# A change to a kernel

A Trainium2 kernel in raw Bass. Each change is traced through the code before it is run; then its result is given, and at the end why.

## The inputs

The reference program's inputs, by name, type and shape:

~~~text
x: float32 [50000, 128]
src: int32 [25000]
dst: int32 [25000]
edge_type_200: int32 [25000]
L0_gnn_rel_embed: float32 [200, 128]
L0_gnn_W_r1: float32 [128, 128]
L0_gnn_W_sl1: float32 [128, 128]
L0_gnn_W_el1: float32 [128, 128]
L0_gnn_W_r2: float32 [128, 128]
L0_gnn_W_sl2: float32 [128, 128]
L0_gnn_W_el2: float32 [128, 128]
L1_gnn_Wq: float32 [128, 128]
L1_gnn_bq: float32 [128]
L1_gnn_Wk: float32 [128, 128]
L1_gnn_bk: float32 [128]
L1_gnn_Wv: float32 [128, 128]
L1_gnn_bv: float32 [128]
L1_gnn_Wo: float32 [128, 128]
L1_gnn_bo: float32 [128]
L1_gnn_g1: float32 [128]
L1_gnn_b1: float32 [128]
L1_gnn_g2: float32 [128]
L1_gnn_b2: float32 [128]
L1_gnn_W1: float32 [128, 512]
L1_gnn_bf1: float32 [512]
L1_gnn_W2: float32 [512, 128]
L1_gnn_bf2: float32 [128]
~~~

## The kernel

This version passes the check below. Parts that the changes do not touch are left out, as marked.

~~~python
from contextlib import ExitStack
import concourse.bass as bass
from concourse import mybir
F32 = mybir.dt.float32
I32 = mybir.dt.int32
U8 = mybir.dt.uint8
U16 = mybir.dt.uint16
BF16 = mybir.dt.bfloat16
ALU = mybir.AluOpType
ACT = mybir.ActivationFunctionType
AX_X = mybir.AxisListType.X
P = 128
D = 128
HEADS, HD = 8, 16
# ... lines 15 to 18 left out
LOW = 1e30
SKIP = 60000
GT = 4
GROUP = GT * P
W = 2 * P
TYPE, SEG, FROM_PREV, TO_NEXT = range(4)
# ... lines 25 to 29 left out
        self.before = [0] * len(self)
# ... lines 31 to 35 left out
def wait(eng, sem, value):
    if not isinstance(value, int) or value > 0:
        eng.wait_ge(sem, value)
def heads(ap):
    return ap.rearrange("p (h d) -> p h d", h=HEADS)
def gnn_program(nc, x, src, dst, edge_type_200, L0_gnn_rel_embed, L0_gnn_W_r1, L0_gnn_W_sl1, L0_gnn_W_el1,
# ... lines 42 to 45 left out
    E = src.shape[0]
    GE = -(-E // GROUP)
    T = GE * GT
    Q = T // 2
# ... lines 50 to 56 left out
    EDGES = GE * GROUP
# ... lines 58 to 68 left out
    open_max = nc.dram_tensor("open_max", [2 * Q, HEADS], F32).ap()
    root = ExitStack()
    with root:
# ... lines 72 to 75 left out
        def sb(name, shape, dt=F32, ctx=root):
            return ctx.enter_context(nc.sbuf_tensor(named(name), shape, dt))
        def ps(name, ctx):
            return ctx.enter_context(nc.psum_tensor(named(name), [P, 512], F32))
        in_use = []
        def sem(name, ctx):
            in_use.append(ctx.enter_context(nc.semaphore(named(name))))
            return in_use[-1]
# ... lines 84 to 110 left out
        ident = sb("ident", [P, P])
# ... lines 112 to 135 left out
        done_col = sb("done_col", [P, T])
        done_t = sb("done_t", [Q, W])
        same_prev = sb("same_prev", [Q, W])
        same_next = sb("same_next", [Q, W])
        in_first = sb("in_first", [Q, W])
        in_last = sb("in_last", [Q, W])
        after = sb("after", [Q, Q])
        before = sb("before", [Q, Q])
        first_last = sb("first_last", [Q, 2 * Q])
        dst_fl = sb("dst_fl", [Q, 2])
        def prepare():
            with ExitStack() as c:
# ... lines 148 to 168 left out
                sides = sb("sides", [Q, 2, 2], F32, c)
# ... lines 170 to 196 left out
                dve_done = sem("dve_done", c)
# ... lines 198 to 208 left out
                turned = sem("turned", c)
# ... lines 210 to 213 left out
                block = program(c)
                @block.gpsimd
                def _(e):
# ... lines 217 to 244 left out
                def _(e):
# ... lines 246 to 266 left out
                def _(e):
                    for n, a in enumerate((L1_gnn_Wv, L1_gnn_Wq, L1_gnn_Wk)):
                        e.dma_start(w_vqk[:, n * D:(n + 1) * D], a).then_inc(loaded, 16)
                    for n, a in enumerate((L1_gnn_g1, L1_gnn_b1, L1_gnn_g2, L1_gnn_b2)):
                        e.dma_start(gcol[:, n:n + 1], a.rearrange("(p a) -> p a", a=1)).then_inc(loaded, 16)
                    e.dma_start(bf2_rows[:], L1_gnn_bf2.partition_broadcast(P)).then_inc(loaded, 16)
                    for n, a in enumerate((L1_gnn_bv, L1_gnn_bq, L1_gnn_bk)):
                        e.dma_start(vecs[:, n:n + 1], a.rearrange("(p a) -> p a", a=1)).then_inc(loaded, 16)
                    e.dma_start(bo_rows[:], L1_gnn_bo.partition_broadcast(P)).then_inc(loaded, 16)
                    e.dma_start(w_o[:], L1_gnn_Wo).then_inc(loaded, 16)
                    e.dma_start(w_1[:], L1_gnn_W1).then_inc(loaded, 16)
                    e.dma_start(w_2[:], L1_gnn_W2.rearrange("(c p) n -> p c n", p=P)).then_inc(loaded, 16)
                    e.dma_start(bf1[:], L1_gnn_bf1.rearrange("(c p) -> p c", p=P), allow_slow_non_contiguous=True).then_inc(loaded, 16)
                    e.wait_ge(deg_ready, 1)
                    e.activation(norm_f[:], tmp[:], ACT.Sqrt).then_inc(root_ready, 1)
                @block.tensor
                def _(e):
# ... lines 284 to 288 left out
                    def to_columns(n, t):
                        for s in range(2):
                            at = (n % 2) * T + s * Q
                            mm = e.transpose((*p_col, p_row)[n // 2][:, at:at + Q], t[:, s * P:(s + 1) * P], ident[0:Q, 0:Q])
                        mm.then_inc(turned, 1)
# ... lines 294 to 311 left out
                def _(e):
                    made = [0]
                    def chain(ins):
                        made[0] += 1
                        ins.then_inc(dve_done, 1)
                        e.wait_ge(dve_done, made[0])
# ... lines 318 to 357 left out
                    for s in range(2):
                        half = slice(s * P, (s + 1) * P)
# ... lines 360 to 396 left out
                    def by_half(t):
# ... lines 398 to 413 left out
        def dense(x_src):
            XN, PN, SN = 16, 8, 4
            with ExitStack() as c:
# ... lines 417 to 467 left out
                block = program(c)
# ... lines 469 to 479 left out
                def _(e):
                    for m in range(NG):
                        wait(e, dst_stored[m % PN], 16 * (m // PN))
                        for j in range(2):
                            e.indirect_dma_start(out=x_dst[:, m % PN, j, :], out_offset=None, in_=x,
                                                 in_offset=bass.IndirectOffsetOnAxis(ap=idx[:, DST, 2 * m + j:2 * m + j + 1], axis=0))\
                                .then_inc(gathered[m % PN], 16)
                        if m < EARLY * GT:
                            e.indirect_dma_start(out=x_src[:, m, :], out_offset=None, in_=x,
                                                 in_offset=bass.IndirectOffsetOnAxis(ap=idx[:, SRC, m:m + 1], axis=0))\
                                .then_inc(early_in, 16)
                @block.sync
                def _(e):
# ... lines 493 to 529 left out
                def _(e):
# ... lines 531 to 571 left out
                def _(e):
# ... lines 573 to 582 left out
                    for n in range(STEPS):
# ... lines 584 to 607 left out
                        if at_step(n, A + 8):
                            g = n - A - 8
                            e.wait_ge(shift_ready, g + 1)
                            for a in range(ON_ACT):
                                row = x_in[:, g % XN, a, :]
# ... lines 613 to 620 left out
                def _(e):
                    def count_below(k, half):
                        e.wait_ge(signs_ready, k * GT + 2 * half + 2)
                        wait(e, below_ready, 2 * k + half)
                        pair = p_s[half][:, 0:2 * (P + 1)].rearrange("p (j i) -> p j i", j=2)
# ... lines 626 to 634 left out
                    for n in range(STEPS):
# ... lines 636 to 675 left out
                        if at_step(n, A + 7):
                            g = n - A - 7
                            for a in range(ON_ACT, GT):
                                row = x_in[:, g % XN, a, :]
# ... lines 680 to 695 left out
                    made = [T]
                    def chain(ins):
                        made[0] += 1
                        ins.then_inc(place_done, 1)
                        e.wait_ge(place_done, made[0])
# ... lines 701 to 715 left out
        def layer(l, e_h):
            RN, HN, ON = 8, 6, 8
            FIRST = SEG if l else TYPE
            AHEAD = HN if l else 10
            with ExitStack() as c:
# ... lines 721 to 764 left out
                block = program(c)
# ... lines 766 to 775 left out
                def _(e):
# ... lines 777 to 805 left out
                def _(e):
# ... lines 807 to 824 left out
                def _(e):
# ... lines 826 to 870 left out
                def _(e):
                    for n in range(STEPS):
# ... lines 873 to 883 left out
                        if l and at_step(n, A + 8):
                            g = n - A - 8
                            e.wait_ge(shift_ready, g + 1)
                            for j in range(GT):
                                row = out_rows[:, g % ON, j, :]
# ... lines 889 to 901 left out
                def _(e):
# ... lines 903 to 985 left out
        def attention(values, logits):
            SN, ON = 6, 4
            with ExitStack() as c:
# ... lines 989 to 1031 left out
                block = program(c)
# ... lines 1033 to 1040 left out
                def _(e):
                    for n in range(STEPS):
                        if at_step(n, 0):
                            k = n
                            wait(e, src_normed, k - SN + 1)
                            for j in range(GT):
                                t = group(k) * GT + j
                                e.indirect_dma_start(out=x_src[:, k % SN, j, :], out_offset=None, in_=x_rows,
                                                     in_offset=bass.IndirectOffsetOnAxis(ap=idx[:, X_SRC, t:t + 1], axis=0))\
                                    .then_inc(gathered[k % SN], 16)
                @block.sync
                def _(e):
                    for n in range(STEPS):
                        if at_step(n, OUT):
                            k = n - OUT
                            e.wait_ge(vd_ready, k + 1)
                            e.dma_start(group_of(edge_v, group(k)), v_dst[:, k % ON, :, :].rearrange("p j d -> p (j d)"))\
                                .then_inc(stored[k % ON], 16)
                        if at_step(n, 0):
                            k = n
                            wait(e, dstT_ready, GT * (k - SN + 1))
                            e.dma_start(rows[:, k % SN, :, :], edge_row(group(k), TO_NEXT, TO_NEXT + 1)).then_inc(rows_in[k % SN], 16)
                            wait(e, dst_normed, k - SN + 1)
                            e.dma_start(x_dst[:, k % SN, :, :], edges_of(x_rows, group(k)))\
                                .then_inc(dst_in[k % SN], 16)
                    for k in range(ON):
                        e.wait_ge(stored[k], 16 * len(range(k, GE, ON)))
                @block.tensor
                def _(e):
# ... lines 1070 to 1114 left out
                def _(e):
                    for n in range(STEPS):
# ... lines 1117 to 1133 left out
                        if at_step(n, AHEAD + 1):
# ... lines 1135 to 1137 left out
                            for j in range(GT):
                                ins = e.activation(normed[:, k % 2, 0, j, :], x_dst[:, k % SN, j, :], ACT.Identity,
                                                   scale=rstd[:, k % 2, j:j + 1], bias=shift[:, k % 2, j:j + 1])
                            ins.then_inc(dst_normed, 1)
                        if at_step(n, AHEAD + 3):
# ... lines 1143 to 1148 left out
                            e.activation(v_dst[:, k % ON, :, :].rearrange("p j d -> p (j d)"), p_vd[:], ACT.Copy).then_inc(vd_ready, 1)
                        if at_step(n, AHEAD + 4):
                            k = n - AHEAD - 4
                            e.wait_ge(summed, k + 1)
                            e.activation(logits[:, group(k) * GT:(group(k) + 1) * GT, :].rearrange("p j h -> p (j h)"),
                                         p_sum[:, 0:GT * 2 * HEADS], ACT.Copy).then_inc(logit_ready, 1)
                @block.vector
                def _(e):
                    def carry(k, j):
                        at = slice(j * P, (j + 1) * P)
                        made = GT * k + GT - 1 - j
# ... lines 1160 to 1167 left out
                        e.wait_ge(dstT_ready, made)
                        s, first = (k % 2, (j + 1) * P) if j < GT - 1 else ((k - 1) % 2, 0)
# ... lines 1170 to 1174 left out
                    for n in range(STEPS):
                        if at_step(n, AHEAD):
                            k = n - AHEAD
                            e.wait_ge(dst_in[k % SN], 16 * (k // SN + 1))
                            e.wait_ge(gathered[k % SN], gathered.after(k % SN, GT * (k // SN + 1)))
# ... lines 1180 to 1184 left out
                        if at_step(n, AHEAD + 1):
# ... lines 1186 to 1191 left out
                            e.reciprocal(rstd[:, k % 2, :], std[:, k % 2, :]).then_inc(rstd_ready, 1)
                        if at_step(n, AHEAD + 2):
                            carry(n - AHEAD - 2, 3)
                        if at_step(n, AHEAD + 1):
                            e.wait_ge(rstd_ready, k + 1)
                            e.tensor_tensor(rstd[:, k % 2, 0:GT], rstd[:, k % 2, 0:GT], done_col[:, t:t + GT], ALU.mult).then_inc(kept_ready, 1)
# ... lines 1198 to 1205 left out
                        if at_step(n, AHEAD + 1):
                            wait(e, src_turned, k - 1)
                            for j in range(GT):
                                ins = e.tensor_scalar(normed[:, k % 2, 1, j, :], x_src[:, k % SN, j, :], mv[:, k % 3, GT + j, 0:1],
                                                      rstd[:, k % 2, GT + j:GT + j + 1], ALU.subtract, ALU.mult)
# ... lines 1211 to 1221 left out
                        if at_step(n, AHEAD + 3):
                            k = n - AHEAD - 3
                            e.wait_ge(qT_ready, k + 1)
                            wait(e, summed, k - 1)
                            for a, p_k, made, done in ((1, p_ks, ks_prod, prod_s_ready), (0, p_kd, kd_prod, prod_d_ready)):
# ... lines 1227 to 1379 stand in the diff
                mate = sb("mate", [P, 2, GROUP], F32, c)
                w_src = sb("w_src", [P, 2, GT, D], F32, c)
                w_own = sb("w_own", [P, 2, GT, D], F32, c)
# ... lines 1383 to 1385 left out
                p_att = [ps(f"p_att{s}", c) for s in range(3)]
                p_out = [ps(f"p_out{s}", c) for s in range(3)]
                rows_in = sems("rows_in", RN, c)
                xv_in = sems("xv_in", VN, c)
                bias_ready = sem("bias_ready", c)
                mate_ready = sem("mate_ready", c)
                src_ready = sem("src_ready", c)
                own_ready = sem("own_ready", c)
                att_prod = sem("att_prod", c)
# ... lines 1395 to 1402 stand in the diff
                    return 0 <= n - lag < GE
                def group_heads(g, first):
                    return alpha[:, g * GT:(g + 1) * GT, first:first + HEADS].unsqueeze(3).to_broadcast([P, GT, HEADS, HD])
                def split(t):
                    return t.rearrange("p j (h d) -> p j h d", h=HEADS)
                @block.sync
                def _(e):
                    for n in range(STEPS):
                        if at_step(n, 0):
                            g = n
                            wait(e, attT_ready, GT * (g - RN + 1))
                            wait(e, mate_ready, g - RN + 1)
                            e.dma_start(rows[:, g % RN, :, :], edge_row(g, SEG, FROM_PREV + 1)).then_inc(rows_in[g % RN], 16)
                            wait(e, scattered[g % VN], scattered.after(g % VN, GT * (g // VN)))
                            e.dma_start(xv[:, g % VN, :, X2, :], group_of(edge_v, g).rearrange("p (j d) -> p j d", j=GT))\
                                .then_inc(xv_in[g % VN], 16)
                            e.dma_start(xv[:, g % VN, :, X1, :], edges_of(x_rows, g)).then_inc(xv_in[g % VN], 16)
                @block.gpsimd
                def _(e):
                    e.memset(one_row[:], 1.0).then_inc(bias_ready, 1)
                    for j in range(GT):
                        e.tensor_copy(bias_row[:, j, :], att_bias[0:1, :]).then_inc(bias_ready, 1)
                    for g in range(GE):
                        e.wait_ge(row_ready, g + 1)
                        for j in range(GT):
                            t = g * GT + j
                            e.indirect_dma_start(out=both_table.rearrange("n a d -> n (a d)"),
                                                 in_=xv[:, g % VN, j, :, :].rearrange("p a d -> p (a d)"), in_offset=None,
                                                 out_offset=bass.IndirectOffsetOnAxis(ap=idx[:, AT_END, t:t + 1], axis=0),
                                                 bounds_check=N - 1, oob_is_err=False).then_inc(scattered[g % VN], 16)
                    for k in range(VN):
                        e.wait_ge(scattered[k], scattered.after(k, GT * len(range(k, GE, VN))))
                @block.tensor
                def _(e):
                    e.wait_ge(bias_ready, 1 + GT)
                    for n in range(STEPS):
                        if at_step(n, AHEAD + 1):
# ... lines 1440 to 1444 left out
                            for j in range(GT):
                                at = slice(j * P, (j + 1) * P)
                                e.matmul(p_att[g % 3][:, at], w_src[:, g % 2, j, :], mate[:, g % 2, at], start=True, stop=False)
                                mm = e.matmul(p_att[g % 3][:, at], w_own[:, g % 2, j, :], ident[:], start=False, stop=True)
                            mm.then_inc(att_prod, 1)
                        if at_step(n, AHEAD + 2):
# ... lines 1451 to 1453 left out
                            for j in range(GT):
                                at = slice(j * P, (j + 1) * P)
                                e.wait_ge(attT_ready, GT * g + j + 1)
                                mm = e.matmul(p_out[g % 3][:, at], attT[:, g % 2, at], w_o[:], start=False, stop=(j == GT - 1))
# ... lines 1458 to 1463 stand in the diff
                                g = n - AHEAD - 1
                                t = g * GT + j
                                at = slice(j * P, (j + 1) * P)
# ... lines 1467 to 1470 left out
                                else:
                                    e.wait_ge(attT_ready, t)
                                    s, end = (t - 1) // GT % 2, (t - 1) % GT * P + P - 1
                                    e.scalar_tensor_tensor(out=attT[:, g % 2, at],
                                                           in0=tile_row(rows[:, g % RN, :, :], j, FROM_PREV - SEG),
                                                           scalar=attT[:, s, end:end + 1], in1=p_att[g % 3][:, at],
# ... lines 1477 to 1482 stand in the diff
                                                group_heads(g, 0), ALU.mult).then_inc(own_ready, 1)
                            if j == 1 and at_step(n, AHEAD):
                                g = n - AHEAD
                                e.tensor_tensor(split(w_src[:, g % 2, :, :]), split(values[:, g * GT:(g + 1) * GT, :]),
                                                group_heads(g, HEADS), ALU.mult).then_inc(src_ready, 1)
                            if j == 2 and at_step(n, AHEAD):
                                g = n - AHEAD
                                e.wait_ge(rows_in[g % RN], 16 * (g // RN + 1))
                                e.tensor_tensor(mate[:, g % 2, :].rearrange("p (q c i) -> p q c i", q=2, c=2),
                                                rows[:, g % RN, :, 0:W].rearrange("p q (c i) -> p q c i", c=2),
                                                seg_col[:, g * GT:(g + 1) * GT].rearrange("p (q c) -> p q c", q=2)
                                                .unsqueeze(3).to_broadcast([P, 2, 2, P]), ALU.is_equal).then_inc(mate_ready, 1)
                            if j == 3 and at_step(n, AHEAD + 3):
                                g = n - AHEAD - 3
                                e.wait_ge(out_prod, g + 1)
# ... lines 1498 to 1503 stand in the diff
                xs = sb("xs", [P, XN, GT, 2, D], F32, c)
                normed = sb("normed", [P, 2, GT, D], F32, c)
                nT = sb("nT", [P, 2, GROUP], F32, c)
                g_T = sb("g_T", [P, 2, FCH, GROUP], F32, c)
                res = sb("res", [P, RN, GT, D], F32, c)
# ... lines 1509 to 1517 left out
                p_n = [ps(f"p_n{s}", c) for s in range(2)]
                p_f = [ps(f"p_f{s}", c) for s in range(FCH)]
                p_y = [ps(f"p_y{s}", c) for s in range(2)]
                xs_loaded = sems("xs_loaded", XN, c)
                stored = sems("stored", RN, c)
                x2_ready = sem("x2_ready", c)
                pair_ready = sem("pair_ready", c)
                both_ready = sem("both_ready", c)
# ... lines 1526 to 1542 left out
                block = program(c)
# ... lines 1544 to 1551 left out
                def _(e):
                    for n in range(STEPS):
                        if at_step(n, A + 11):
                            g = n - A - 11
                            if g == NG - 1:
                                e.wait_ge(stored[(g - 1) % RN], 16 * ((g - 1) // RN + 1))
                            e.wait_ge(res_ready, g + 1)
                            e.dma_start(rows(out, g).rearrange("(p a) d -> p (a d)", a=GT), res[:, g % RN, :, :].rearrange("p a d -> p (a d)"))\
                                .then_inc(stored[g % RN], 16)
                        if at_step(n, 0):
                            g = n
                            wait(e, res_ready, g - XN + 1)
                            wait(e, both_ready, g - XN + 1)
# ... lines 1565 to 1567 left out
                    for k in range(RN):
                        e.wait_ge(stored[k], 16 * len(range(k, NG, RN)))
                @block.gpsimd
                def _(e):
# ... lines 1572 to 1587 left out
                def _(e):
# ... lines 1589 to 1612 left out
                def _(e):
                    for n in range(STEPS):
# ... lines 1615 to 1619 left out
                        for ch in range(FCH):
# ... lines 1621 to 1626 left out
                            if at_step(n, A + 10):
                                g = n - A - 10
                                if ch == 0:
                                    e.wait_ge(shift2_ready, g + 1)
                                    wait(e, stored[g % RN], 16 * (g // RN))
                                ins = e.activation(res[:, g % RN, ch, :], xs[:, g % XN, ch, X1, :], ACT.Identity,
                                                   scale=rstd2[:, g % 2, ch:ch + 1], bias=shift2[:, g % 2, ch:ch + 1])
# ... lines 1634 to 1636 left out
                def _(e):
                    def over_rows(row):
                        return row[:].unsqueeze(1).to_broadcast([P, GT, D])
                    for n in range(STEPS):
                        if at_step(n, A + 7):
# ... lines 1642 to 1644 left out
                            e.wait_ge(both_ready, g + 1)
# ... lines 1646 to 1697 left out
                        if at_step(n, A + 4):
# ... lines 1699 to 1701 left out
                            e.tensor_tensor(x1, x1, over_rows(bf2_rows), ALU.add).then_inc(both_ready, 1)
        prepare()
        with ExitStack() as edges:
            e_h = sb("e_h", [P, T, D], F32, edges)
            dense(e_h)
            for l in range(2):
                layer(l, e_h)
        with ExitStack() as att:
# ... lines 1710 to 1717 stand in the diff
        'L1_gnn_Wv', 'L1_gnn_bv', 'L1_gnn_Wo', 'L1_gnn_bo', 'L1_gnn_g1', 'L1_gnn_b1', 'L1_gnn_g2', 'L1_gnn_b2',
        'L1_gnn_W1', 'L1_gnn_bf1', 'L1_gnn_W2', 'L1_gnn_bf2']
def kernel(**inputs):
# ... lines 1721 to 1726 left out
    for name in _INS:
        a = _np.ascontiguousarray(inputs[name])
        arrays[f"in_{name}_dram"] = a
        args.append(nc.dram_tensor(f"in_{name}_dram", a.shape, _mybir.dt.from_np(a.dtype), kind="ExternalInput").ap())
    out = nc.dram_tensor("out_0_dram", inputs['x'].shape, _mybir.dt.float32, kind="ExternalOutput").ap()
# ... lines 1732 to 1734 left out
~~~

## The check

Each version is built for the chip and then run in the instruction-level simulator with its race detector on. The run must end, and the outputs must be finite and agree with the reference within bounds. A version can fail by a data race, a semaphore race, a deadlock, NaN or inf, wrong values, a read of memory that it has not written, or a refusal by the build. The simulator fills memory that was never written with NaN and refuses most reads of bytes that still belong to an earlier tile.

## Change 1, to the kernel above

~~~diff
--- before.py
+++ after.py
@@ -1227,153 +1227,245 @@
                                 e.wait_ge(made, k + 1)
                                 e.scalar_tensor_tensor(out=prod[:, k % 2, a, :], in0=p_k[:], scalar=bias_vqk[:, 2:3],
                                                        in1=qT[:, k % 2, :], op0=ALU.add, op1=ALU.mult).then_inc(done, 1)
-        def softmax(logits, alpha):
+        def softmax(logits, sums):
             SCALE = 1.0 / HD ** 0.5
-            H2 = 2 * HEADS
+            PAIRS = HEADS // 2
+            BANKS = 7
+            TURN_BOTH, TURN_TOP, TURN_WEIGHT, TURN_SUM = range(0, 4 * PAIRS, PAIRS)
+            FIRST, LAST = range(2)
+            BOUND = 1e33
             with ExitStack() as c:
-                logit_t = sb("logit_t", [Q, H2, W], F32, c)
-                both = sb("both", [Q, HEADS, W], F32, c)
-                gap_prev = sb("gap_prev", [Q, HEADS, W], F32, c)
-                gap_next = sb("gap_next", [Q, HEADS, W], F32, c)
+                both = sb("both", [P, HEADS, T], F32, c)
+                run = sb("run", [Q, 2, 2, W], F32, c)
                 top = sb("top", [Q, HEADS, W], F32, c)
-                top_next = sb("top_next", [Q, HEADS, W], F32, c)
-                low_first = sb("low_first", [Q, W], F32, c)
-                low_last = sb("low_last", [Q, W], F32, c)
-                sides = sb("sides", [Q, 2, HEADS], F32, c)
-                all_sides = sb("all_sides", [Q, 2 * Q, HEADS], F32, c)
-                miss = sb("miss", [Q, 2, 2 * Q], F32, c)
-                cand = top_next[:, :, 0:2 * Q]
-                top_side = sb("top_side", [Q, 2, HEADS], F32, c)
-                z_side = sb("z_side", [Q, 2, HEADS], F32, c)
-                p_turn = [ps(f"p_turn{s}", c) for s in range(7)]
-                p_z = ps("p_z", c)
-                dve_done = sem("dve_done", c)
-                turned = sem("turned", c)
-                turned_out = sem("turned_out", c)
+                total = sb("total", [Q, HEADS, W], F32, c)
+                gap_prev = sb("gap_prev", [Q, 2, W], F32, c)
+                gap_next = sb("gap_next", [Q, 2, W], F32, c)
+                keep_prev = sb("keep_prev", [Q, 2, W], F32, c)
+                keep_next = sb("keep_next", [Q, 2, W], F32, c)
+                row_order = sb("row_order", [HEADS, Q, 2], F32, c)
+                link = sb("link", [HEADS, 2 * Q + 1], F32, c)
+                side_top = sb("side_top", [Q, 2, HEADS], F32, c)
+                side_row = sb("side_row", [HEADS, Q, 2], F32, c)
+                side_run = sb("side_run", [HEADS, Q, 2], F32, c)
+                chain_top = sb("chain_top", [HEADS, Q, 2], F32, c)
+                side_gap = sb("side_gap", [Q, 2, HEADS], F32, c)
+                to_chain = sb("to_chain", [Q, 2, HEADS], F32, c)
+                to_row = sb("to_row", [Q, 2, HEADS], F32, c)
+                side_sum = sb("side_sum", [Q, 2, HEADS], F32, c)
+                other_sum = sb("other_sum", [Q, 2, HEADS], F32, c)
+                p_turn = [ps(f"p_turn{s}", c) for s in range(BANKS)]
+                p_side = ps("p_side", c)
+                both_ready = sem("both_ready", c)
+                gap_masks = sem("gap_masks", c)
+                keep_masks = sem("keep_masks", c)
+                order_ready = sem("order_ready", c)
+                link_ready = sem("link_ready", c)
+                both_turned = sem("both_turned", c)
+                top_turned = sem("top_turned", c)
+                weight_turned = sem("weight_turned", c)
+                sum_turned = sem("sum_turned", c)
+                ran = sem("ran", c)
+                top_ready = sem("top_ready", c)
+                gap_ready = sem("gap_ready", c)
+                weight_ready = sem("weight_ready", c)
                 sides_ready = sem("sides_ready", c)
-                sides_out = sem("sides_out", c)
-                sides_in = sem("sides_in", c)
-                gaps_ready = sem("gaps_ready", c)
-                exp_done = sem("exp_done", c)
-                z_ready = sem("z_ready", c)
-                z_open = sem("z_open", c)
-                alpha_ready = sem("alpha_ready", c)
-                alpha_turned = sem("alpha_turned", c)
-                alpha_out = sem("alpha_out", c)
+                sides_turned = sem("sides_turned", c)
+                chain_step = sem("chain_step", c)
+                chain_ready = sem("chain_ready", c)
+                chain_back = sem("chain_back", c)
+                side_gap_ready = sem("side_gap_ready", c)
+                factors_ready = sem("factors_ready", c)
+                total_ready = sem("total_ready", c)
+                side_sum_ready = sem("side_sum_ready", c)
+                others_ready = sem("others_ready", c)
+                other_step = sem("other_step", c)
+                fixed = sem("fixed", c)
+                sum_out = sem("sum_out", c)
                 block = program(c)
-                self_logit, edge_logit = logit_t[:, 0:HEADS, :], logit_t[:, HEADS:H2, :]
                 def flat(t):
                     return t.rearrange("p h i -> p (h i)")
-                def over_heads(mask):
-                    return mask[:].unsqueeze(1).to_broadcast([Q, HEADS, W])
-                @block.sync
-                def _(e):
+                def twice(mask):
+                    return mask[:].unsqueeze(1).to_broadcast([Q, 2, W])
+                def pair(n):
+                    return slice(2 * n, 2 * n + 2)
+                def turned_rows(t, first):
+                    return t[:, :, first:first + 2].rearrange("p (q c) h -> p c h q", c=2)
+                def bank(at, n):
+                    return p_turn[(at + n) % BANKS]
+                def bank_columns(at, n):
+                    return bank(at, n)[:, 0:4 * Q].rearrange("p (c h q) -> p c h q", c=2, h=2)
+                @block.gpsimd
+                def _(e):
+                    e.memset(link[:], 0.0).then_inc(link_ready, 1)
+                    e.tensor_copy(row_order[:], first_last[0:HEADS, :].rearrange("p (s q) -> p q s", s=2)).then_inc(order_ready, 1)
+                    e.tensor_copy(keep_prev[:], twice(same_prev))
+                    e.tensor_copy(keep_next[:], twice(same_next)).then_inc(keep_masks, 1)
+                @block.tensor
+                def _(e):
+                    def to_rows(at, n, columns_of, done):
+                        for s in range(2):
+                            for half in range(2):
+                                mm = e.transpose(bank(at, n)[0:Q, (2 * s + half) * P:(2 * s + half + 1) * P], columns_of(half, 2 * n + s), ident[:])
+                        mm.then_inc(done, 1)
+                    def to_columns(at, n, t, done):
+                        for half in range(2):
+                            for s in range(2):
+                                mm = e.transpose(bank(at, n)[:, (2 * half + s) * Q:(2 * half + s + 1) * Q],
+                                                 t[:, 2 * n + s, half * P:(half + 1) * P], ident[0:Q, 0:Q])
+                        mm.then_inc(done, 1)
+                    def both_of(half, h):
+                        return both[:].rearrange("p h (q c) -> p c h q", c=2)[:, half, h, :]
+                    def weight_of(half, h):
+                        return logits[:].rearrange("p (q c) h -> p c q h", c=2)[:, half, :, HEADS + h]
+                    def turn_top(n):
+                        e.wait_ge(top_ready, n + 1)
+                        to_columns(TURN_TOP, n, top, top_turned)
+                    def turn_weight(n):
+                        e.wait_ge(weight_ready, n + 1)
+                        to_rows(TURN_WEIGHT, n, weight_of, weight_turned)
+                    for n in range(PAIRS):
+                        e.wait_ge(both_ready, n + 1)
+                        to_rows(TURN_BOTH, n, both_of, both_turned)
+                    turn_top(0)
+                    turn_top(1)
+                    turn_top(2)
+                    e.wait_ge(ran, 2)
+                    turn_weight(0)
+                    turn_top(3)
                     e.wait_ge(sides_ready, 1)
                     for s in range(2):
-                        e.dma_start(open_max[s * Q:(s + 1) * Q, :], sides[:, s, :]).then_inc(sides_out, 16)
-                    e.wait_ge(sides_out, 32)
-                    e.dma_start(all_sides[:].rearrange("p q h -> p (q h)"),
-                                open_max.rearrange("q h -> (q h)").partition_broadcast(Q)).then_inc(sides_in, 16)
-                @block.tensor
-                def _(e):
-                    for n in range(HEADS):
-                        wait(e, turned_out, n - 6)
-                        for s in range(2):
-                            for half in range(2):
-                                by_half = logits[:].rearrange("p (q c) h -> p c q h", c=2)
-                                at = (2 * s + half) * P
-                                mm = e.transpose(p_turn[n % 7][0:Q, at:at + P], by_half[:, half, :, 2 * n + s], ident[:])
-                        mm.then_inc(turned, 1)
-                    e.wait_ge(z_ready, 1)
-                    e.matmul(p_z[0:Q, 0:HEADS], before[:], sides[:, 0, :], start=True, stop=True)
-                    e.matmul(p_z[0:Q, HEADS:H2], after[:], sides[:, 1, :], start=True, stop=True).then_inc(z_open, 1)
-                    e.wait_ge(turned_out, HEADS)
-                    for n in range(HEADS):
-                        e.wait_ge(alpha_ready, 1 if n >= HEADS // 2 else 2)
-                        wait(e, alpha_out, n - 6)
-                        for half in range(2):
-                            for s in range(2):
-                                at = (2 * half + s) * Q
-                                mm = e.transpose(p_turn[n % 7][:, at:at + Q], logit_t[:, 2 * n + s, half * P:(half + 1) * P],
-                                                 ident[0:Q, 0:Q])
-                        mm.then_inc(alpha_turned, 1)
+                        mm = e.transpose(p_side[0:HEADS, s * Q:(s + 1) * Q], side_top[:, s, :], ident[0:Q, 0:Q])
+                    mm.then_inc(sides_turned, 1)
+                    e.wait_ge(ran, 3)
+                    turn_weight(1)
+                    e.wait_ge(ran, 4)
+                    turn_weight(2)
+                    e.wait_ge(chain_ready, 1)
+                    for s in range(2):
+                        mm = e.transpose(p_side[0:Q, 2 * Q + s * HEADS:2 * Q + (s + 1) * HEADS], chain_top[:, :, s], ident[0:HEADS, 0:HEADS])
+                    mm.then_inc(chain_back, 1)
+                    e.wait_ge(gap_ready, 2)
+                    turn_weight(3)
+                    e.wait_ge(side_sum_ready, 1)
+                    e.matmul(p_side[0:Q, 3 * Q:3 * Q + HEADS], before[:], side_sum[:, FIRST, :], start=True, stop=True)
+                    e.matmul(p_side[0:Q, 3 * Q + HEADS:3 * Q + 2 * HEADS], after[:], side_sum[:, LAST, :], start=True, stop=True)\
+                        .then_inc(others_ready, 1)
+                    for n in range(PAIRS):
+                        e.wait_ge(fixed, min(4 * n + 6, 4 * PAIRS))
+                        e.wait_ge(gap_ready, 2 * PAIRS)
+                        e.wait_ge(ran, PAIRS + 1)
+                        to_columns(TURN_SUM, n, total, sum_turned)
                 @block.scalar
                 def _(e):
-                    for n in range(HEADS):
-                        e.wait_ge(turned, n + 1)
-                        e.activation(flat(logit_t[:, 2 * n:2 * n + 2, :]), p_turn[n % 7][0:Q, :], ACT.Copy).then_inc(turned_out, 1)
-                    e.wait_ge(gaps_ready, 1)
-                    e.activation(flat(edge_logit), flat(both[:]), ACT.Exp, scale=SCALE).then_inc(exp_done, 1)
-                    e.activation(flat(self_logit), flat(gap_prev[:]), ACT.Exp, scale=SCALE).then_inc(exp_done, 1)
-                    for n in range(HEADS):
-                        e.wait_ge(alpha_turned, n + 1)
-                        by_half = alpha[:].rearrange("p (q c) h -> p c q h", c=2)
-                        for half in range(2):
-                            ins = e.activation(by_half[:, half, :, 2 * n:2 * n + 2],
-                                               p_turn[n % 7][:, 2 * half * Q:2 * (half + 1) * Q].rearrange("p (h q) -> p q h", h=2), ACT.Copy)
-                        ins.then_inc(alpha_out, 1)
+                    def weigh(n):
+                        for a, first in enumerate((HEADS, 0)):
+                            e.wait_ge(gap_ready, 2 * n + a + 1)
+                            row = turned_rows(logits, first + 2 * n)
+                            ins = e.activation(row, row, ACT.Exp, scale=SCALE)
+                            if a == 0:
+                                ins.then_inc(weight_ready, 1)
+                    for n in range(PAIRS):
+                        weigh(n)
+                    e.wait_ge(side_gap_ready, 1)
+                    e.activation(to_chain[:], side_gap[:], ACT.Exp, scale=SCALE).then_inc(factors_ready, 1)
+                    e.activation(to_row[:], side_gap[:], ACT.Exp, scale=-SCALE).then_inc(factors_ready, 1)
+                    for n in range(PAIRS):
+                        e.wait_ge(sum_turned, n + 1)
+                        e.activation(turned_rows(sums, 2 * n), bank_columns(TURN_SUM, n), ACT.Copy).then_inc(sum_out, 1)
                 @block.vector
                 def _(e):
-                    made = [0]
-                    def chain(ins):
-                        made[0] += 1
-                        ins.then_inc(dve_done, 1)
-                        e.wait_ge(dve_done, made[0])
-                    e.tensor_scalar(gap_prev[:], over_heads(same_prev), -1.0, LOW, ALU.add, ALU.mult)
-                    e.tensor_scalar(gap_next[:], over_heads(same_next), -1.0, LOW, ALU.add, ALU.mult)
-                    e.tensor_scalar(low_first[:], in_first[:], -1.0, LOW, ALU.add, ALU.mult)
-                    e.tensor_scalar(low_last[:], in_last[:], -1.0, LOW, ALU.add, ALU.mult)
-                    for s in range(2):
-                        e.tensor_scalar(miss[:, s, :], first_last[:], dst_fl[:, s:s + 1], None, ALU.is_equal)
-                    e.wait_ge(turned_out, HEADS)
-                    chain(e.tensor_tensor(both[:], self_logit, edge_logit, ALU.max))
-                    e.tensor_tensor_scan(flat(top[:]), flat(gap_prev[:]), flat(both[:]), -LOW, ALU.add, ALU.max)
-                    chain(e.tensor_tensor_scan(flat(top_next[:])[:, ::-1], flat(gap_next[:])[:, ::-1], flat(both[:])[:, ::-1], -LOW,
-                                               ALU.add, ALU.max))
-                    e.tensor_copy(sides[:, 0, :], top_next[:, :, 0])
-                    e.tensor_copy(sides[:, 1, :], top[:, :, W - 1]).then_inc(sides_ready, 1)
-                    e.wait_ge(sides_ready, 1)
-                    chain(e.tensor_tensor(top[:], top[:], top_next[:], ALU.max))
-                    for s in range(2):
-                        chain(e.tensor_scalar(miss[:, s, :], miss[:, s, :], -1.0, LOW, ALU.add, ALU.mult))
-                    e.tensor_copy(gap_next[:], over_heads(same_next))
-                    e.wait_ge(sides_in, 16)
-                    for s in range(2):
-                        chain(e.tensor_tensor(cand, all_sides[:].rearrange("p q h -> p h q"),
-                                              miss[:, s, :].unsqueeze(1).to_broadcast([Q, HEADS, 2 * Q]), ALU.add))
-                        chain(e.tensor_reduce(top_side[:, s, :], cand, AX_X, ALU.max))
-                    for s, inside in enumerate((low_first, low_last)):
-                        for h in range(HEADS):
-                            ins = e.scalar_tensor_tensor(out=top[:, h, :], in0=inside[:], scalar=top_side[:, s, h:h + 1],
-                                                         in1=top[:, h, :], op0=ALU.add, op1=ALU.max)
-                        chain(ins)
-                    e.tensor_tensor(both[:], edge_logit, top[:], ALU.subtract)
-                    e.tensor_tensor(gap_prev[:], self_logit, top[:], ALU.subtract).then_inc(gaps_ready, 1)
-                    weight, self_weight = edge_logit, self_logit
-                    e.wait_ge(exp_done, 2)
-                    chain(e.tensor_copy(gap_prev[:], over_heads(same_prev)))
-                    e.tensor_tensor_scan(flat(top[:]), flat(gap_prev[:]), flat(weight), 0.0, ALU.mult, ALU.add)
-                    chain(e.tensor_tensor_scan(flat(top_next[:])[:, ::-1], flat(gap_next[:])[:, ::-1], flat(weight)[:, ::-1], 0.0,
-                                               ALU.mult, ALU.add))
-                    e.tensor_copy(sides[:, 0, :], top[:, :, W - 1])
-                    e.tensor_copy(sides[:, 1, :], top_next[:, :, 0]).then_inc(z_ready, 1)
-                    e.wait_ge(z_ready, 1)
-                    chain(e.tensor_tensor(both[:], self_weight, weight, ALU.subtract))
-                    chain(e.tensor_tensor(top[:], top[:], top_next[:], ALU.add))
-                    chain(e.tensor_tensor(top[:], top[:], both[:], ALU.add))
-                    e.wait_ge(z_open, 1)
-                    chain(e.tensor_copy(z_side[:].rearrange("p s h -> p (s h)"), p_z[0:Q, 0:H2]))
-                    for s, inside in enumerate((in_first, in_last)):
-                        for h in range(HEADS):
-                            ins = e.scalar_tensor_tensor(out=top[:, h, :], in0=inside[:], scalar=z_side[:, s, h:h + 1],
-                                                         in1=top[:, h, :], op0=ALU.mult, op1=ALU.add)
-                        chain(ins)
-                    chain(e.reciprocal(flat(top[:]), flat(top[:])))
-                    e.tensor_tensor(weight, weight, top[:], ALU.mult).then_inc(alpha_ready, 1)
-                    chain(e.tensor_tensor(top[:], top[:], over_heads(done_t), ALU.mult))
-                    e.tensor_tensor(self_weight, self_weight, top[:], ALU.mult).then_inc(alpha_ready, 1)
-        def weighted(values, alpha):
-            RN, VN = 6, 9
+                    def largest_to_here(n):
+                        e.wait_ge(both_turned, n + 1)
+                        e.tensor_tensor_scan(flat(run[:, n % 2, :, :]), flat(gap_prev[:]), bank(TURN_BOTH, n)[0:Q, :], -LOW,
+                                             ALU.add, ALU.max).then_inc(ran, 1)
+                    def largest(n):
+                        e.wait_ge(ran, n + 1)
+                        e.tensor_tensor_scan(flat(top[:, pair(n), :])[:, ::-1], flat(gap_next[:])[:, ::-1],
+                                             flat(run[:, n % 2, :, :])[:, ::-1], -LOW, ALU.add, ALU.max).then_inc(top_ready, 1)
+                    def gaps(n):
+                        e.wait_ge(top_turned, n + 1)
+                        for first in (HEADS, 0):
+                            row = turned_rows(logits, first + 2 * n)
+                            e.tensor_tensor(row, row, bank_columns(TURN_TOP, n), ALU.subtract).then_inc(gap_ready, 1)
+                    def sum_to_here(n):
+                        e.wait_ge(weight_turned, n + 1)
+                        e.tensor_tensor_scan(flat(run[:, n % 2, :, :]), flat(keep_prev[:]), bank(TURN_WEIGHT, n)[0:Q, :], 0.0,
+                                             ALU.mult, ALU.add).then_inc(ran, 1)
+                    def sum_of_all(n):
+                        e.wait_ge(ran, PAIRS + n + 1)
+                        e.tensor_tensor_scan(flat(total[:, pair(n), :])[:, ::-1], flat(keep_next[:])[:, ::-1],
+                                             flat(run[:, n % 2, :, :])[:, ::-1], 0.0, ALU.mult, ALU.max).then_inc(total_ready, 1)
+                    def add_others(n, s):
+                        for h in (2 * n, 2 * n + 1):
+                            e.scalar_tensor_tensor(out=total[:, h, :], in0=(in_first, in_last)[s][:], scalar=other_sum[:, s, h:h + 1],
+                                                   in1=total[:, h, :], op0=ALU.mult, op1=ALU.add).then_inc(fixed, 1)
+                    for n in range(PAIRS):
+                        e.tensor_tensor(both[:, pair(n), :].rearrange("p h t -> p t h"), logits[:, :, pair(n)],
+                                        logits[:, :, HEADS + 2 * n:HEADS + 2 * n + 2], ALU.max).then_inc(both_ready, 1)
+                    e.tensor_scalar(gap_prev[:], twice(same_prev), -1.0, LOW, ALU.add, ALU.mult).then_inc(gap_masks, 1)
+                    e.tensor_scalar(gap_next[:], twice(same_next), -1.0, LOW, ALU.add, ALU.mult).then_inc(gap_masks, 1)
+                    e.wait_ge(order_ready, 1)
+                    e.wait_ge(link_ready, 1)
+                    order = row_order[:].rearrange("p q s -> p (q s)")
+                    e.tensor_tensor(link[:, 1:2 * Q], order[:, 1:2 * Q], order[:, 0:2 * Q - 1], ALU.is_equal).then_inc(link_ready, 1)
+                    e.wait_ge(gap_masks, 2)
+                    largest_to_here(0)
+                    e.wait_ge(link_ready, 2)
+                    e.tensor_scalar(link[:], link[:], -1.0, LOW, ALU.add, ALU.mult).then_inc(link_ready, 1)
+                    largest_to_here(1)
+                    largest(0)
+                    largest_to_here(2)
+                    largest(1)
+                    gaps(0)
+                    largest_to_here(3)
+                    largest(2)
+                    gaps(1)
+                    largest(3)
+                    e.wait_ge(top_ready, PAIRS)
+                    e.tensor_copy(side_top[:, FIRST, :], top[:, :, 0])
+                    e.tensor_copy(side_top[:, LAST, :], top[:, :, W - 1]).then_inc(sides_ready, 1)
+                    gaps(2)
+                    e.wait_ge(sides_turned, 1)
+                    e.wait_ge(link_ready, 3)
+                    e.tensor_copy(side_row[:], p_side[0:HEADS, 0:2 * Q].rearrange("p (s q) -> p q s", s=2)).then_inc(chain_step, 1)
+                    gaps(3)
+                    e.wait_ge(chain_step, 1)
+                    e.tensor_tensor_scan(side_run[:].rearrange("p q s -> p (q s)"), link[:, 0:2 * Q],
+                                         side_row[:].rearrange("p q s -> p (q s)"), -LOW, ALU.add, ALU.max).then_inc(chain_step, 1)
+                    e.wait_ge(keep_masks, 1)
+                    sum_to_here(0)
+                    e.wait_ge(chain_step, 2)
+                    e.tensor_tensor_scan(chain_top[:].rearrange("p q s -> p (q s)")[:, ::-1], link[:, 1:2 * Q + 1][:, ::-1],
+                                         side_run[:].rearrange("p q s -> p (q s)")[:, ::-1], -LOW, ALU.add, ALU.max).then_inc(chain_ready, 1)
+                    sum_to_here(1)
+                    sum_of_all(0)
+                    e.wait_ge(chain_back, 1)
+                    e.tensor_tensor(side_gap[:].rearrange("p s h -> p (s h)"), side_top[:].rearrange("p s h -> p (s h)"),
+                                    p_side[0:Q, 2 * Q:2 * Q + 2 * HEADS], ALU.subtract).then_inc(side_gap_ready, 1)
+                    sum_to_here(2)
+                    sum_of_all(1)
+                    sum_to_here(3)
+                    e.wait_ge(factors_ready, 2)
+                    e.tensor_scalar(to_row[:], to_row[:], BOUND, None, ALU.min).then_inc(other_step, 1)
+                    sum_of_all(2)
+                    sum_of_all(3)
+                    e.wait_ge(total_ready, PAIRS)
+                    e.tensor_tensor(side_sum[:, FIRST, :], total[:, :, W - 1], to_chain[:, LAST, :], ALU.mult)
+                    e.tensor_tensor(side_sum[:, LAST, :], total[:, :, 0], to_chain[:, FIRST, :], ALU.mult).then_inc(side_sum_ready, 1)
+                    e.wait_ge(others_ready, 1)
+                    e.wait_ge(other_step, 1)
+                    e.tensor_tensor(other_sum[:].rearrange("p s h -> p (s h)"), p_side[0:Q, 3 * Q:3 * Q + 2 * HEADS],
+                                    to_row[:].rearrange("p s h -> p (s h)"), ALU.mult).then_inc(other_step, 1)
+                    e.wait_ge(other_step, 2)
+                    add_others(0, FIRST)
+                    for n in range(PAIRS):
+                        if n + 1 < PAIRS:
+                            add_others(n + 1, FIRST)
+                        e.wait_ge(fixed, 4 * n + 2)
+                        add_others(n, LAST)
+        def weighted(values, alpha, sums):
+            RN, VN = 6, 7
             with ExitStack() as c:
                 rows = sb("rows", [P, RN, 2, 2 * W], U8, c)
                 xv = sb("xv", [P, VN, GT, 2, D], F32, c)
@@ -1395,8 +1487,12 @@
                 attT_ready = sem("attT_ready", c)
                 out_prod = sem("out_prod", c)
                 row_ready = sem("row_ready", c)
+                alpha_step = sem("alpha_step", c)
                 block = program(c)
                 AHEAD = 3
+                BATCH = 7
+                OPS = 5
+                assert OPS < BATCH
                 OUT = AHEAD + 4
                 STEPS = GE + OUT + 1
                 def at_step(n, lag):
@@ -1458,6 +1554,24 @@
                             mm.then_inc(out_prod, 1)
                 @block.vector
                 def _(e):
+                    def divide(b, op):
+                        at = slice(b * BATCH * GT, min((b + 1) * BATCH * GT, T))
+                        total, own, edge = sums[:, at, :], alpha[:, at, 0:HEADS], alpha[:, at, HEADS:2 * HEADS]
+                        done = done_col[:, at].unsqueeze(2).to_broadcast([P, done_col[:, at].shape[1], HEADS])
+                        wait(e, alpha_step, OPS * b + op)
+                        if op == 0:
+                            ins = e.tensor_tensor(total, total, own, ALU.add)
+                        elif op == 1:
+                            ins = e.reciprocal(total, total)
+                        elif op == 2:
+                            ins = e.tensor_tensor(edge, edge, total, ALU.mult)
+                        elif op == 3:
+                            ins = e.tensor_tensor(total, total, done, ALU.mult)
+                        else:
+                            ins = e.tensor_tensor(own, own, total, ALU.mult)
+                        ins.then_inc(alpha_step, 1)
+                    for op in range(OPS):
+                        divide(0, op)
                     for n in range(STEPS):
                         for j in range(GT):
                             if at_step(n, AHEAD + 1):
@@ -1477,6 +1591,7 @@
                                                            op0=ALU.mult, op1=ALU.add).then_inc(attT_ready, 1)
                             if j == 0 and at_step(n, AHEAD):
                                 g = n - AHEAD
+                                e.wait_ge(alpha_step, OPS * (g // BATCH + 1))
                                 e.wait_ge(xv_in[g % VN], 32 * (g // VN + 1))
                                 wait(e, att_prod, g - 1)
                                 e.tensor_tensor(split(w_own[:, g % 2, :, :]), split(xv[:, g % VN, :, X2, :]),
@@ -1498,6 +1613,9 @@
                                 e.wait_ge(own_ready, g + 1)
                                 e.tensor_tensor(xv[:, g % VN, :, X2, :], p_out[g % 3][:].rearrange("p (j d) -> p j d", j=GT),
                                                 xv[:, g % VN, :, X1, :], ALU.add).then_inc(row_ready, 1)
+                        b, op = (n - AHEAD - 1) // BATCH + 1, (n - AHEAD - 1) % BATCH
+                        if n > AHEAD and op < OPS and b * BATCH < GE:
+                            divide(b, op)
         def ffn():
             XN, RN = 14, 4
             with ExitStack() as c:
@@ -1710,8 +1828,9 @@
             logits = sb("logits", [P, T, 2 * HEADS], F32, att)
             values = sb("values", [P, T, D], F32, att)
             attention(values, logits)
-            softmax(logits, logits)
-            weighted(values, logits)
+            sums = sb("sums", [P, T, HEADS], F32, att)
+            softmax(logits, sums)
+            weighted(values, logits, sums)
         ffn()
 _INS = ['x', 'src', 'dst', 'edge_type_200', 'L0_gnn_rel_embed', 'L0_gnn_W_r1', 'L0_gnn_W_sl1', 'L0_gnn_W_el1',
         'L0_gnn_W_r2', 'L0_gnn_W_sl2', 'L0_gnn_W_el2', 'L1_gnn_Wq', 'L1_gnn_bq', 'L1_gnn_Wk', 'L1_gnn_bk',
~~~

### Trace

1. Hunks in order.
 - `softmax`: the signature takes `sums`. Row buffers `run`, `top`, `total`, two gap masks, two keep masks and small chain buffers replace `logit_t`, `top_next`, `miss` and `all_sides`. PSUM is `p_turn` (7 banks) and `p_side`. All semaphores are renamed. The sync program and the DRAM trip through `open_max` go, and a gpsimd program comes.
 - `weighted`: takes `sums`, and `VN` falls from 9 to 7.
 - Adds `alpha_step`, `BATCH = 7`, `OPS = 5`.
 - Adds `divide`, with five calls before the loop.
 - Adds a wait on `alpha_step` at j == 0.
 - Adds one `divide` at the end of a step.
 - The caller allocates `sums` [P, T, 8].

2. Space. The removed slice `top_next[:, :, 0:2 * Q]` bounds 2Q by W = 256, so T <= 256. Old softmax row buffers: 16384 + 5 * 8192 = 57344 bytes, plus small ones. New: `both` 32T <= 8192, `run` 4096, `top` and `total` 16384, four masks 8192, with `sums` 32T <= 8192. That is 45056 plus about 4 KiB, which is smaller. In `weighted`, two fewer `xv` slots save 2 * 4096 = 8192 and `sums` costs at most 8192. No growth. PSUM is 7 + 1 = 8 banks.

3. Bank reuse. The offsets 0, 4, 8, 12 modulo 7 give both 0,1,2,3; top 4,5,6,0; weight 1,2,3,4; sum 5,6,0,1. Could a transpose overwrite an unread bank?
 - top(3), bank 0: read by `largest_to_here(0)`; PE has already waited for `ran` 2.
 - weight(0), (1), (2), banks 1, 2, 3: PE waits for `ran` 2, 3, 4, exactly the reads of both(1), (2), (3).
 - weight(3), bank 4: gaps(0) gives `gap_ready` 2, which is waited for.
 - sum(0), (1), (2): `gap_ready` 8 covers gaps(1), (2), (3).
 - sum(3), bank 1: `sum_to_here(0)` is the fifth `ran`, and PE waits for `PAIRS + 1` = 5.
 Every reuse is covered, and bank collisions with it.

4. `p_side`. Transposes fill columns 0..2Q; DVE copies them to `side_row` (`chain_step` 1). PE writes 2Q.. only after `chain_ready`, which follows both chain scans. DVE reads that for `side_gap`; PE writes 3Q.. after `side_sum_ready`, which follows `factors_ready` 2, itself behind `side_gap_ready`. Each matmul has start=True and stop=True, with no group left open, so the cleared has_written bits that the Trainium skill's PSUM page describes lose nothing. The last column is 3Q + 16 <= 400.

5. Does the four-engine order close a cycle? DVE: run 0, 1; largest 0; run 2; largest 1; gaps(0) needs `top_turned` 1, available from `top_ready` 1. Run 3, largest 2, gaps(1), largest 3, sides, gaps(2) need only top 0..2. PE then sits at weight(0), needing `weight_ready` 1, which ACT gives after `gap_ready` 1. Next come top(3) and the side transposes. DVE passes `sides_turned`, gaps(3), the first chain scan and sum 0. `chain_ready` follows. Sum 1 needs weight(1): `ran` 3 and `gap_ready` 3, done. PE's weight(2) needs `gap_ready` 5, done, then `chain_back`. Weight(3) needs `gap_ready` 7, done. ACT ends `weigh(3)` before waiting for `side_gap_ready`, which DVE gives without ACT's factors. There is no cycle.

6. `run` has two slots. Slot 0: run 0, largest 0 reads, run 2, largest 2 reads, sum 0, all 0 reads, sum 2, all 2 reads. Slot 1: run 1, largest 1, run 3, largest 3, sum 1, all 1, sum 3, all 3. Each rewrite is issued after its reader on DVE. The skill's VectorE page says the next op starts only once the pipe has emptied, and ops held off that way cannot overtake a read. Reads after writes have explicit waits: `ran` n + 1 and `PAIRS + n + 1`.

7. `fixed`: add(0,F) makes 2; add(1,F) 4; wait 2; add(0,L) 6; add(2,F) 8; wait 6 (4 needed); add(1,L) 10; add(3,F) 12; wait 10 (8 needed); add(2,L) 14; wait 14; add(3,L) 16. PE waits for 6, 10, 14, 16: each pair is complete at that value.

8. Semaphore races. `link_ready` is raised by gpsimd once and by DVE twice. DVE waits for 1 before its own first increment, so only the memset can meet it; 2 and 3 then have a unique order. The others have one incrementing engine each. `keep_masks` comes with the second Pool copy, and each core does its share of the first before the second.

9. `sum_of_all` uses `ALU.max` where addition might be expected. Does it give the segment sum? `run` holds prefix sums of exponentials, never decreasing inside a segment. Backward, total[i] = max(keep * total[i+1], run[i]) carries the last prefix, the whole sum; at a boundary keep is 0. Correct. The old forward + backward + self - weight is the whole edge sum plus self; `divide` op 0 adds `own`.

10. Chain. `row_order` interleaves (q, s). link[i] compares i with i-1; the backward scan reads link[i+1], with link[2Q] = 0 turned into -LOW. A new segment adds -1e30 and takes its own maximum. The old code compared all pairs; this needs equal ends to be adjacent, which the matrices `before`, `after` and the segment masks suggest. The sort itself is left out.

11. Scales. Row sums are relative to the row's own maximum; `to_chain` = exp(S*(row - chain)) <= 1 brings them to the chain, `to_row` brings them back. FIRST of the matmul takes the LAST side's total and its LAST factor, as `before` wants; AFTER mirrors it. A finite `to_row` above 1e33 is cut to 1e33 before use; an infinite one needs a gap above about 350. 1e33 times at most 32768 edges stays below 3.4e38. A row spanned by one segment adds both sides, as before.

12. Layout. `to_columns` writes (half, s, q); `bank_columns` reads (c, h, q); `turned_rows` maps t = 2q + c. `to_rows` writes (s, half), matching flat [2, W]. Patterns have three free dims, a form the existing `mate` comparison uses too. Each scan has one PSUM input; gpsimd touches SBUF only. All T tiles and 8 heads of `sums` are written by ACT, and `divide` comes in the next block.

13. `divide`. Batch 0 is done before the loop. Batch 1 at n = 4..8; group 7 is read at n = 10 with a wait for 10. Batch 2 at n = 11..15; group 14 at n = 17. In general the last op is at 7b + 1 and first use at 7b + 3. A short last batch runs iff b * 7 < GE and is clipped by T. Batches never overlap the groups being read: at n = 4, group 1 is in batch 0. Op 3 overwrites `total` after op 2 by its wait. The arithmetic gives edge/total and own*done/total, as before.

14. `VN = 7`. The load of g at step g waits for the scatter of g - 7, whose row is made at DVE step g - 1; DVE needs g at g + 3. No cycle. `scattered.after` uses g // VN and the tail uses range(k, GE, VN), both following VN.

15. Weighing. No fault was found in ordering, counts, space or arithmetic. The riskiest new access is the sum(3) transpose into bank 1 over weight(0), closed by `e.wait_ge(ran, PAIRS + 1)`. Residual risks are the unseen sort and padding. The forecast is a pass.

Verdict before the run: it passes the check (chance of passing: 84 in 100).

### Result

The version failed with a data race.

~~~text
RaceCondition: Single-core race (core 0)
WRITE(run_1) without proper synchronization with prior op READ(run_1) which is DVE instruction #4858, but this WRITE is only synchronized with DVE instructions through #4855.
Prior Instruction I-29139 : DVE TensorScalarPtr wait:S[ran_1]>=1 out=[dt.float32@top_1_set+511:[[2048, 98], [-1, 512]]] in=[dt.float32@gap_next_1_set+511:[[512, 98], [-1, 512]], -1000000000000000000000000000000, dt.float32@run_1_set+511:[[1024, 98], [-1, 512]]] op0=AluOpType.add reverse0=False op1=AluOpType.max reverse1=False apply_transpose=False is_tensor_scalar_addr=False is_scalar_tensor_tensor=True is_tensor_tensor_scan=True negate_second_output=False  update:S[top_ready_1]++1
Current Instruction I-29141 : DVE TensorScalarPtr wait:S[both_turned_1]>=3 out=[dt.float32@run_1_set:[[1024, 98], [1, 512]]] in=[dt.float32@gap_prev_1_set:[[512, 98], [1, 512]], -1000000000000000000000000000000, dt.float32@p_turn2_1_set:[[512, 98], [1, 512]]] op0=AluOpType.add reverse0=False op1=AluOpType.max reverse1=False apply_transpose=False is_tensor_scalar_addr=False is_scalar_tensor_tensor=True is_tensor_tensor_scan=True negate_second_output=False  update:S[ran_1]++1
~~~

## Trying a fix

The message names a write-after-read on `run` inside DVE. The prior #4858 is `largest(0)`, which reads slot 0 and raises `top_ready` to 1. The current write is `largest_to_here(2)`, into slot 2 % 2 = 0, and waits only for `both_turned` 3. DVE is synchronized through #4855, three instructions earlier: `largest_to_here(0)`, by `ran` >= 1. The change's two-slot `run`, reused without waiting for its reader, set this off; step 6 relied on issue order. The same slip stands in `largest_to_here(3)` after `largest(1)`, and in `sum_to_here(2)` and `(3)` after `sum_of_all(0)` and `(1)`. `sum_to_here(0)` and `(1)` follow the wait for `top_ready` `PAIRS`. The repair here waits for the reader n - 2, `top_ready` or `total_ready` at n - 1; inside the two helpers it covers every call.

~~~diff
--- before.py
+++ after.py
@@ -1377,4 +1377,5 @@
                 def _(e):
                     def largest_to_here(n):
+                        wait(e, top_ready, n - 1)
                         e.wait_ge(both_turned, n + 1)
                         e.tensor_tensor_scan(flat(run[:, n % 2, :, :]), flat(gap_prev[:]), bank(TURN_BOTH, n)[0:Q, :], -LOW,
@@ -1390,4 +1391,5 @@
                             e.tensor_tensor(row, row, bank_columns(TURN_TOP, n), ALU.subtract).then_inc(gap_ready, 1)
                     def sum_to_here(n):
+                        wait(e, total_ready, n - 1)
                         e.wait_ge(weight_turned, n + 1)
                         e.tensor_tensor_scan(flat(run[:, n % 2, :, :]), flat(keep_prev[:]), bank(TURN_WEIGHT, n)[0:Q, :], 0.0,
~~~

Each rewrite of a `run` slot now follows the completion of its reader. The counts 1 and 2 come from DVE instructions already issued, so no cycle opens, and the helper `wait` skips counts below 1. No space or semaphore is added. What remains is a fault hidden behind the first: interleaved columns of `logits` are touched by DVE, ACT and PE at once, and the sorting of segments and the padding rest on left-out lines. A pass is likely. Chance of passing: 83 in 100.

The patched version passed the check.

The run confirms that the waits on `top_ready` and `total_ready` at n - 1 clear the race and leave the results within bounds; the patched version was not run on a chip. It cures the fault without excess order: each count is the slot's last reader. The `total_ready` line was not tested alone. What goes is the freedom to start a rewrite before its reader completes.

## Why change 1 failed

The deciding rule comes from the message: queue order on DVE does not order a write after an earlier read; a wait or an explicit drain must. Before the change, the sum scan's rewrite of `top` followed `e.wait_ge(exp_done, 2)`, which ACT raises after `gaps_ready`.

Harm on a chip is unclear. The Trainium skill's VectorE page describes a pipe drain between ops, says that an op that is not held starts earlier, and measures stale same-engine reads after writes.

The trace in hindsight. Step 6 went wrong. It listed the right order ("run 0, largest 0 reads, run 2") and then closed with "the next op starts only once the pipe has emptied". That stretched a drain the page calls a start-to-start gap, and skipped its remark that an op not held starts earlier. Asking which wait before `largest_to_here(2)` covers the completion of `largest(0)` would have found none. The message shows one of the four unguarded rewrites; the patched version guards them all.

Step 12's "Each scan has one PSUM input" is also false: the backward and chain scans read SBUF only. So is step 1's "All semaphores are renamed": `sides_ready` keeps its name. The bank, `fixed` and batch counts of steps 3, 7 and 13 hold on recount. Step 15's "No fault was found in ordering" falls with step 6.

To carry over. When a change rewrites a buffer, or one of its slots, after a read on the same engine, find for each rewrite the wait or the drain that covers the completion of the last reader of those bytes. DVE issue order does not satisfy this check's race detector.
